# A change to a kernel

A Trainium2 kernel in raw Bass. Each change is traced through the code before it is run; then its result is given, and at the end why.

## The inputs

From the reference program:

~~~python
kernel_name = 'mk_vit_tower_d1_tok_img1024_r4_437778'
~~~

The reference program's inputs, by name, type and shape:

~~~text
x: float32 [16, 256, 64, 2]
L0_tok_log_dt: float32 [256]
L0_tok_inv_A_real: float32 [256, 64]
L0_tok_A_imag: float32 [256, 64]
L0_tok_B_ri: float32 [256, 64, 2]
L0_attn_Wq: float32 [256, 256]
L0_attn_bq: float32 [256]
L0_attn_Wk: float32 [64, 256]
L0_attn_bk: float32 [64]
L0_attn_Wv: float32 [64, 256]
L0_attn_bv: float32 [64]
L0_attn_Wo: float32 [256, 256]
L0_attn_bo: float32 [256]
L0_ffn_Ws1: float32 [256, 128]
L0_ffn_Ws2: float32 [128, 256]
L0_ffn_W1: float32 [8, 256, 128]
L0_ffn_W2: float32 [8, 128, 256]
L0_ffn_Wr: float32 [256, 8]
~~~

## The kernel

This version passes the check below. Parts that the changes do not touch are left out, as marked.

~~~python
from contextlib import ExitStack
import numpy as np
import concourse.bass as bass
from concourse import mybir
F32 = mybir.dt.float32
BF16 = mybir.dt.bfloat16
I32 = mybir.dt.int32
ACT = mybir.ActivationFunctionType
ALU = mybir.AluOpType
AX = mybir.AxisListType
P = 128
CH, SEQ, NS = 16, 256, 64
D = 256
TT = SEQ // P
A_N, B_N = 4, 64
NH, NKV, HD = 16, 4, 16
GQ = NH // NKV
QK_COLS = (NH + NKV) * HD
QKV = QK_COLS + NKV * HD
COL = 32
STACK = 6 * HD
KROWS = STACK + 3
UNITS = NH // 2
SCALE = 1.0 / float(np.sqrt(HD))
EPS = 1e-5
FF = 128
NE = 8
GH = 8
GROUPS = P // GH
GC = 2 * GH * B_N
class Batch:
    def __init__(self, base, half, shift):
        self.n = base + shift if isinstance(base, int) else base + shift
        self.static = isinstance(base, int)
        self.parity = shift % 2 if not self.static else self.n % 2
        self.half = half + shift // 2 if not self.static else self.n // 2
        self.back = lambda k: Batch(base, half, shift - k)
    @property
    def real(self):
        return not self.static or 0 <= self.n < CH
    def index(self):
        return slice(self.n, self.n + 1) if self.static else bass.ds(self.n, 1)
def steps(eng, step):
    for s in range(-2, 2):
        step(Batch(s, None, 0))
    with eng.Fori(1, CH // 2 - 2) as i:
        for par in range(2):
            step(Batch(2 * i, i, par))
    for s in range(CH - 4, CH + 2):
        step(Batch(s, None, 0))
def vit_block_kernel(nc, xh, log_dt, inv_a, a_imag, b_ri, wqkv, bqkv, wo, bo, ws1, ws2, w1, w2, wr,
                     cos_t, sin_t, ident_d, out):
    with ExitStack() as ctx:
        def sb(name, shape, dt=F32):
            return ctx.enter_context(nc.sbuf_tensor(name, shape, dt))
        def sem(name):
            return ctx.enter_context(nc.semaphore(name))
        h_feat = sb("h_feat", [P, CH, A_N, P])
        h_all = sb("h_all", [P, CH, TT, D])
        region = sb("region", [P, 8192])
        arena = sb("arena", [P, 12032])
        x2_keep = nc.dram_tensor("x2_keep", [CH, P, 2 * SEQ], F32, kind="Internal").ap()
# ... lines 63 to 90 left out
        neg_max = sb("neg_max", [P, TT, NKV, GQ])
        neg_max_t = sb("neg_max_t", [NH, SEQ])
        max_rest = sb("max_rest", [NH, SEQ])
        max_parts = [sb(f"max_parts{i}", [NH, 3, SEQ], BF16) for i in range(2)]
        ctx_sum = sb("ctx_sum", [P, TT, GQ, NKV])
        ctx_n = sb("ctx_n", [P, TT, NKV, GQ, HD])
        hid_relu = sb("hid_relu", [FF, SEQ])
        hid = sb("hid", [FF, SEQ])
        logits = sb("logits", [P, CH, TT * NE])
        pk = arena[:, 0:4608].rearrange("p (m r h) -> p m r h", m=9, r=2)
        ea = arena[:, 4608:6656].rearrange("p (m h) -> p m h", m=8)
        eb = arena[:, 6656:8704].rearrange("p (m h) -> p m h", m=8)
        da = arena[:, 8704:9728].rearrange("p (m h) -> p m h", m=A_N)
        db = arena[:, 9728:10752].rearrange("p (m h) -> p m h", m=A_N)
        hall_flat = h_all[:].rearrange("p c t f -> p (c t f)")
        ca = hall_flat[:, 0:4096].rearrange("p (c h) -> p c h", c=CH)
        cb = hall_flat[:, 4096:8192].rearrange("p (c h) -> p c h", c=CH)
        pe8 = region[:, 0:4608].rearrange("p (m r h) -> p m r h", m=9, r=2)
        pd = region[:, 4608:6656].rearrange("p (m r h) -> p m r h", m=4, r=2)
        prod = [[region[:, (4 * i + k) * GC:(4 * i + k + 1) * GC] for k in range(4)] for i in range(2)]
        hf_flat = h_feat[:].rearrange("p c a t -> p (c a t)")
        tmp_r = hf_flat[:, 0:2048].rearrange("p (m r h) -> p m r h", m=4, r=2)
        tmp_i = hf_flat[:, 2048:4096].rearrange("p (m r h) -> p m r h", m=4, r=2)
        dmat = hf_flat[:, 4096:6144].rearrange("p (m r h) -> p m r h", m=4, r=2)
        small = hf_flat[:, 6144:8192].rearrange("p (k h) -> p k h", k=8)
        par_sb = arena[:, 10752:12032].rearrange("p (k h) -> p k h", k=5)
        q_max, q_exp = ([region[:, 2048 * (2 * k + i):2048 * (2 * k + i + 1)].bitcast(BF16)
                         .rearrange("p (n t) -> p n t", n=NH) for i in range(2)] for k in range(2))
        k_max, k_exp = ([arena[:, 512 * (2 * k + i):512 * (2 * k + i + 1)].bitcast(BF16)
                         .rearrange("p (j t) -> p j t", j=NKV) for i in range(2)] for k in range(2))
        probs = [arena[:, 2048 + 2048 * i:2048 + 2048 * (i + 1)].rearrange("p (j f) -> p j f", j=NKV)
                 for i in range(2)]
        xn, x_t, xn2, ctx_t, x2_t0, x2_t1 = (arena[:, o:o + 512].rearrange("p (k t) -> p k t", k=2)
                                             for o in range(6144, 9216, 512))
        x2_t = [x2_t0, x2_t1]
        ctx_raw = arena[:, 9216:10240].rearrange("p (g t) -> p g t", g=GQ)
        w1_e = arena[:, 0:2 * FF].rearrange("p (k f) -> p k f", k=2)
        w2_e = arena[:, 256:256 + D]
# ... lines 129 to 131 left out
        top1, top2, n_top, exp_gap, gate = (route[:, tiles * k:tiles * (k + 1)] for k in range(5))
        is_top = arena[:, 2048:2048 + tiles * NE].rearrange("p (t e) -> p t e", e=NE)
        others = arena[:, 2304:2304 + tiles * NE].rearrange("p (t e) -> p t e", e=NE)
        weight = arena[:, 2560:2560 + tiles * NE]
        any_gate = sb("any_gate", [P, 2])
        routed_n = sb("routed_n", [1, 1], I32)
        max_ps = ctx.enter_context(nc.psum_tensor("max_ps", [P, 2, 512], F32))
        exp_ps = ctx.enter_context(nc.psum_tensor("exp_ps", [P, 2, 512], F32))
        ctx_ps = [ctx.enter_context(nc.psum_tensor(f"ctx_ps{i}", [P, 512], F32)) for i in range(2)]
        misc = [ctx.enter_context(nc.psum_tensor(f"misc{i}", [P, 512], F32)) for i in range(2)]
        ld_par, ld_c, ld_w, ld_id = sem("ld_par"), sem("ld_c"), sem("ld_w"), sem("ld_id")
        exp_par = sem("exp_par")
        chain = sem("chain")
        pow_e, pow_d = sem("pow_e"), sem("pow_d")
        forms = sem("forms")
        made = sem("made")
        gen_mm, gen_ev = sem("gen_mm"), sem("gen_ev")
        ident_cast = sem("ident_cast")
        consts = sem("consts")
        FILLS = ["t1", "t4a", "t4b", "t2", "qkv0", "qkv1", "t5", "wo", "down", "router", "q00", "q01",
                 "t6", "up", "mt", "q10", "q11", "k01"]
        shift_of = dict(t1=2, down=-2, t4a=-1, t4b=-1, router=-2, t2=2, qkv0=2, qkv1=2, t5=-1, wo=-1,
                        q00=2, q01=2, q10=2, q11=2, k01=2, t6=-1, up=-1, mt=1)
        filled = {k: sem(f"filled_{k}") for k in FILLS}
        taken = {k: sem(f"taken_{k}") for k in FILLS}
# ... lines 157 to 178 left out
        def settle(eng):
            eng.wait_ge(ld_id, 16)
        def if_routed(eng):
            eng.wait_ge(counted, 1)
            rows = eng.value_load(routed_n[0:1, 0:1], min_val=0, max_val=P)
            return eng.If(rows > 0)
        def before(name, s):
            at = FILLS.index(name)
            for k in range(2, 2 * len(FILLS) + 1, 2):
                i = at - k
                other = FILLS[i % len(FILLS)]
                b = s.back(-(i // len(FILLS)) - shift_of[other])
                if b.real:
                    return other, b
            return None, None
        @block.sync
        def _(sp):
            sp.dma_start(par_sb[:, 0, :], log_dt.to_broadcast([P, SEQ])).then_inc(ld_par, 16)
            for half in range(2):
                rows = slice(64 * half, 64 * half + 64)
                sp.dma_start(par_sb[rows, 1, :], inv_a).then_inc(ld_par, 16)
                sp.dma_start(par_sb[rows, 2, :], a_imag).then_inc(ld_par, 16)
                sp.dma_start(par_sb[rows, 3:5, :], b_ri.rearrange("r n h -> n r h")).then_inc(ld_par, 16)
            sp.dma_start(ca, xh.rearrange("r n c h -> (r n) c h")).then_inc(ld_c, 16)
            for half in range(2):
                sp.dma_start(cb[64 * half:64 * half + 64], xh[1 - half]).then_inc(ld_c, 16)
            sp.dma_start(ident[:], ident_d).then_inc(ld_id, 16)
            sp.dma_start(wqkv_sb[:], wqkv.rearrange("(k p) n -> p k n", p=P)).then_inc(ld_w, 16)
            sp.dma_start(wo_sb[:], wo.rearrange("(k p) n -> p k n", p=P)).then_inc(ld_w, 16)
            sp.dma_start(ws1_sb[:], ws1.rearrange("(k p) n -> p k n", p=P)).then_inc(ld_w, 16)
            sp.dma_start(ws2_sb[:], ws2).then_inc(ld_w, 16)
            sp.dma_start(wr_sb[:], wr.rearrange("(k p) n -> p k n", p=P)).then_inc(ld_w, 16)
            sp.dma_start(bqkv_sb[:], bqkv.to_broadcast([P, QKV])).then_inc(ld_w, 16)
            sp.dma_start(bo_sb[:], bo.to_broadcast([P, D])).then_inc(ld_w, 16)
            sp.dma_start(cos_sb[:], cos_t.rearrange("(t p) d -> p t d", p=P)).then_inc(ld_w, 16)
            sp.dma_start(sin_sb[:], sin_t.rearrange("(t p) d -> p t d", p=P)).then_inc(ld_w, 16)
            def load_slice(b):
                if b.static and b.n < 2:
                    sp.wait_ge(gen_ev, GROUPS)
                else:
                    sp.wait_ge(filled["t1"], b.n - 1)
                sp.dma_start(h_slice[b.parity][:], h_feat[:, b.index()].rearrange("p c a t -> p (c a) t")) \
                    .then_inc(sliced[b.parity], 16)
# ... lines 222 to 255 left out
                        sp.dma_start(x2_e.rearrange("p k t -> p (k t)"),
                                     x2_keep[bass.ds(c, 1)].rearrange("c p f -> p (c f)")).then_inc(ex_x, 16)
                sp.wait_ge(ex_add, NE * CH + 1)
                sp.dma_start(out.rearrange("c (t p) f -> p (c t) f", p=P),
                             h_all[:].rearrange("p c t f -> p (c t) f")).then_inc(ex_out, 16)
                sp.wait_ge(ex_out, 16)
        @block.tensor
        def _(pe):
            def generate(half):
                r1, r2, l1, l2 = (prod[half][k].rearrange("p (h t m) -> p h t m", h=GH, t=2) for k in range(4))
                for h in range(GH):
                    pairs = [(r1, l1), (r1, l2), (r2, l1), (r2, l2)]
                    for n, (r, l) in enumerate(pairs):
                        for t in range(2):
                            last = pe.matmul(misc[half][64 * t:64 * t + 64, 64 * h:64 * h + 64],
                                             r[:, h, t, :], l[:, h, t, :], start=(n == 0), stop=(n == 3))
                last.then_inc(gen_mm, 1)
            def group(g, half):
                pe.wait_ge(made, 4 * g + 4)
                if not (isinstance(g, int) and g < 2):
                    pe.wait_ge(gen_ev, g - 1)
                generate(half)
            for g in range(2):
                group(g, g)
            with pe.Fori(1, GROUPS // 2) as i:
                for half in range(2):
                    group(2 * i + half, half)
            pe.wait_ge(ld_id, 16)
            pe.wait_ge(ident_cast, 1)
            pe.wait_ge(ld_w, 16 * 9)
            pe.wait_ge(gen_ev, GROUPS)
            def bank(name, s):
                other, b = before(name, s)
                if other:
                    pe.wait_ge(taken[other], b.n + 1)
                return misc[FILLS.index(name) % 2]
            def transpose_tiles(dst, src):
                for t in range(TT):
                    for k in range(2):
                        last = pe.transpose(dst[:, 256 * k + P * t:256 * k + P * (t + 1)],
                                            src[:, t, P * k:P * (k + 1)], ident[:])
                return last
            def heads_of(u):
                return [(j * GQ + u // 2, j, i) for i, j in enumerate((2 * (u % 2), 2 * (u % 2) + 1))]
# ... lines 300 to 328 left out
            def values(b, g):
                if not b.real:
                    return
                pe.wait_ge(exp_done, UNITS * b.n + 2 * g + 2)
                if g % 2 == 0 and not (b.static and b.n == 0):
                    pe.wait_ge(ctx_out[g // 2], b.n)
                for t in range(TT):
                    for j in range(NKV):
                        last = pe.matmul(ctx_ps[g // 2][COL * j:COL * (j + 1), SEQ * (g % 2):SEQ * (g % 2 + 1)],
                                         v_exp[b.parity][:, t, j, :], probs[g % 2][:, j, SEQ * t:SEQ * (t + 1)],
                                         start=(t == 0), stop=(t == TT - 1))
                last.then_inc(pv_mm, 1)
# ... lines 341 to 459 left out
            with if_routed(pe):
                with pe.Fori(0, NE) as e:
                    with pe.Fori(0, CH) as c:
# ... lines 463 to 466 left out
                        for k in range(2):
                            last = pe.matmul(misc[0][:, 0:SEQ], w1_e[:, k, :], x2_e[:, k, :], start=(k == 0),
                                             stop=(k == 1))
                        last.then_inc(ex_up, 1)
                        pe.wait_ge(ex_hid, n + 1)
                        for t in range(TT):
                            last = pe.matmul(misc[1][:, D * t:D * (t + 1)], hid[:, P * t:P * (t + 1)], w2_e,
                                             start=True, stop=True)
                        last.then_inc(ex_down, 1)
        @block.scalar
        def _(act):
            act.wait_ge(ld_par, 16 * 7)
            act.activation(par_sb[:, 0:2, :], par_sb[:, 0:2, :], ACT.Exp).then_inc(exp_par, 1)
            lo, hi = slice(0, 64), slice(64, 128)
            act.wait_ge(pow_e, 1)
            act.copy(ea[lo], pe8[lo, 0:8, 0, :]).then_inc(forms, 1)
            act.copy(ea[hi], pe8[hi, 0:8, 1, :]).then_inc(forms, 1)
            act.mul(eb[lo], pe8[lo, 0:8, 1, :], -1.0).then_inc(forms, 1)
            act.copy(eb[hi], pe8[hi, 0:8, 0, :]).then_inc(forms, 1)
            act.wait_ge(pow_d, 1)
            act.copy(da[lo], dmat[lo, :, 0, :]).then_inc(forms, 1)
            act.mul(da[hi], dmat[hi, :, 0, :], -1.0).then_inc(forms, 1)
            act.mul(db, dmat[:, :, 1, :], -1.0).then_inc(forms, 1)
            def group(g, half):
                act.wait_ge(gen_mm, g + 1)
                dst = h_feat[:, :, :, g * GH:(g + 1) * GH] if isinstance(g, int) else \
                    h_feat[:, :, :, bass.ds(g * GH, GH)]
                act.copy(dst.rearrange("p c a h -> p h (c a)"),
                         misc[half][:].rearrange("p (h m) -> p h m", h=GH)).then_inc(gen_ev, 1)
            with act.Fori(0, GROUPS // 2) as i:
                for half in range(2):
                    group(2 * i + half, half)
            def take(name, s):
# ... lines 500 to 507 left out
                elif name == "t2":
                    if not (b.static and b.n == 0):
                        act.wait_ge(filled["qkv1"], b.n)
                    act.copy(x_t[:].rearrange("p k t -> p (k t)"), src[:]).then_inc(taken[name], 1)
                elif name in ("q00", "q01", "q10", "q11"):
                    t, half = int(name[1]), int(name[2])
# ... lines 514 to 519 left out
                elif name == "k01":
                    act.copy(k_max[b.parity][0:KROWS].rearrange("p j t -> p (j t)"),
                             src[:].bitcast(BF16)[0:KROWS]).then_inc(taken[name], 1)
                elif name == "t5":
                    if not (b.static and b.n == 0):
                        act.wait_ge(filled["wo"], b.n)
                    act.copy(ctx_t[:].rearrange("p k t -> p (k t)"), src[:]).then_inc(taken[name], 1)
                elif name == "t6":
                    if not (b.static and b.n < 2):
                        act.wait_ge(filled["router"], b.n - 1)
                        act.wait_ge(kept[b.parity], 16 * b.half)
                    act.copy(x2_t[b.parity][:].rearrange("p k t -> p (k t)"), src[:]).then_inc(taken[name], 1)
                elif name == "up":
                    if not (b.static and b.n == 0):
                        act.wait_ge(squared, b.n)
                    act.activation(hid_relu[:], src[:, 0:SEQ], ACT.Relu).then_inc(taken[name], 1)
            def exponentials(s, u):
                if not s.real:
                    return
                act.wait_ge(exp_mm, UNITS * s.n + u + 1)
                g, half = u // 2, u % 2
                if half == 0 and not (s.static and 4 * s.n + g < 2):
                    act.wait_ge(pv_mm, 4 * s.n + g - 1)
                act.activation(probs[g % 2][:, 2 * half:2 * half + 2, :], exp_ps[:], ACT.Exp, scale=SCALE) \
                    .then_inc(exp_done, 1)
            def move_operands(b):
                if not b.real:
                    return
                for name in ("q00", "q01", "q10", "q11", "k01", "qkv1"):
                    act.wait_ge(taken[name], b.n + 1)
                if not (b.static and b.n < 2):
                    act.wait_ge(pv_mm, 4 * (b.n - 1))
                act.dma_start(q_exp[b.parity][0:STACK], q_max[b.parity][0:STACK]).then_inc(copied[b.parity], 16)
                act.dma_start(k_exp[b.parity][0:KROWS], k_max[b.parity][0:KROWS]).then_inc(copied[b.parity], 16)
                act.dma_start(v_exp[b.parity][:], v_max[b.parity][:]).then_inc(copied[b.parity], 16)
# ... lines 555 to 574 left out
            steps(act, step)
            act.wait_ge(gaps, 1)
            act.activation(exp_gap, top2, ACT.Exp).then_inc(gap_exp, 1)
            with if_routed(act):
                with act.Fori(0, NE * CH) as n:
                    act.wait_ge(ex_up, n + 1)
                    act.activation(hid_relu[:], misc[0][:, 0:SEQ], ACT.Relu).then_inc(ex_relu, 1)
        @block.gpsimd
        def _(pool):
            pool.memset(eps_pow[:], -0.5).then_inc(consts, 1)
            pool.memset(k_parts[:, :, :, STACK:KROWS], 1.0).then_inc(consts, 1)
            for i in range(2):
                pool.memset(v_max[i][:], 0.0).then_inc(consts, 1)
            pool.memset(zeros[:], 0.0).then_inc(consts, 1)
            pool.memset(eps_tile[:], EPS).then_inc(consts, 1)
            pool.wait_ge(consts, 6)
            for i in range(2):
                pool.memset(v_max[i][:, :, :, HD:HD + 1], 1.0).then_inc(consts, 1)
            pool.wait_ge(consts, 8)
            pool.wait_ge(ld_w, 16 * 9)
            pool.wait_ge(ld_id, 16)
            pool.tensor_copy(ident_b[:], ident[:]).then_inc(ident_cast, 1)
            def inverse_std(b, k, ag, ve, rs, used):
                pool.wait_ge(ag, 2 * b.n + 2)
                if not (b.static and b.n == 0):
                    pool.wait_ge(used, b.n)
                pool.tensor_tensor(var_eps[k][:], mean_var[k][:, :, 1], eps_tile[:], ALU.add).then_inc(ve, 1)
                pool.wait_ge(ve, b.n + 1)
                pool.tensor_tensor(rstd[k][:], var_eps[k][:], eps_pow[:], ALU.pow).then_inc(rs, 1)
            def rope(b, t):
# ... lines 605 to 616 left out
                half = HD // 2
                def table(tab, lo, hi):
                    return tab[:, t:t + 1, lo:hi].to_broadcast([P, n, hi - lo])
                pool.tensor_tensor(rc, heads, table(cos_sb, 0, HD), ALU.mult).then_inc(rope_m, 1)
                pool.tensor_tensor(rs_[:, :, 0:half], pairs[:, :, :, 1], table(sin_sb, 0, half), ALU.mult) \
                    .then_inc(rope_m, 1)
# ... lines 623 to 625 left out
                if not (b.static and b.n == 0):
                    pool.wait_ge(filled[f"q{t}1"], b.n)
                    pool.wait_ge(filled["k01"], b.n)
                def heads_at(m, lo, n):
                    return m[:, HD * lo:HD * (lo + n)].rearrange("p (n o d) -> p n o d", n=n, o=1)
                qs = q_parts[:, t].rearrange("p n (k d) -> p n k d", k=6)
# ... lines 632 to 636 left out
                done = 8 * (2 * b.n + t)
                pool.tensor_tensor(qs[:, :, 0:3], wide(c_q, 3), wide(s_q, 3), ALU.add).then_inc(part_m, 1)
                pool.tensor_tensor(ks[:, :, 0:4:3], wide(c_k, 2), wide(s_k, 2), ALU.add).then_inc(part_m, 1)
                pool.tensor_tensor(ks[:, :, 5:6], c_k, s_k, ALU.add).then_inc(part_m, 1)
                pool.tensor_tensor(roped_sb[:], rope_c[:], rope_s[:], ALU.add).then_inc(part_m, 1)
                pool.wait_ge(part_m, done + 4)
                pool.tensor_tensor(qs[:, :, 3:5], wide(q, 2), wide(qs[:, :, 0:1], 2), ALU.subtract) \
                    .then_inc(part_m, 1)
                pool.tensor_tensor(ks[:, :, 1:5:3], wide(k, 2), wide(ks[:, :, 0:1], 2), ALU.subtract) \
                    .then_inc(part_m, 1)
                pool.tensor_tensor(c_q, q, qs[:, :, 0:1], ALU.subtract).then_inc(part_m, 1)
                pool.tensor_tensor(c_k, k, ks[:, :, 0:1], ALU.subtract).then_inc(part_m, 1)
                pool.wait_ge(part_m, done + 8)
                pool.tensor_tensor(ks[:, :, 2:3], c_k, ks[:, :, 1:2], ALU.subtract).then_inc(parted, 1)
                pool.tensor_tensor(qs[:, :, 5:6], c_q, qs[:, :, 3:4], ALU.subtract).then_inc(parted, 1)
            def split_max(b):
                pool.wait_ge(taken["mt"], b.n + 1)
                if not (b.static and b.n < 2):
                    pool.wait_ge(max_row[b.parity], 48 * b.half)
                m = max_parts[b.parity]
                pool.tensor_tensor(m[:, 0, :], neg_max_t[:], zeros[:], ALU.add).then_inc(mpart_m, 1)
                pool.wait_ge(mpart_m, 3 * b.n + 1)
                pool.tensor_tensor(max_rest[:], neg_max_t[:], m[:, 0, :], ALU.subtract).then_inc(mpart_m, 1)
                pool.wait_ge(mpart_m, 3 * b.n + 2)
                pool.tensor_tensor(m[:, 1, :], max_rest[:], zeros[:], ALU.add).then_inc(mpart_m, 1)
                pool.wait_ge(mpart_m, 3 * b.n + 3)
                pool.tensor_tensor(m[:, 2, :], max_rest[:], m[:, 1, :], ALU.subtract).then_inc(mparted, 1)
            def step(s):
                b = s.back(-2)
                if b.real:
# ... lines 667 to 669 left out
                    pool.tensor_tensor(h, h, bo_sb[:].rearrange("p (o f) -> p o f", o=1).to_broadcast([P, TT, D]),
                                       ALU.add).then_inc(bias_in, 1)
                    rope(b, 0)
                if s.back(1).real:
                    inverse_std(s.back(1), 1, ag2, ve2, rs2, xn2_done)
                if b.real:
                    rope(b, 1)
                b = s.back(-1)
                if b.real:
                    split_max(b)
            steps(pool, step)
        @block.vector
        def _(dve):
            links = [0]
            def link(ins):
                links[0] += 1
                ins.then_inc(chain, 1)
                dve.wait_ge(chain, links[0])
            log_p, a_p, im_p, br_p, bi_p = (par_sb[:, k, :] for k in range(5))
            half_dt, na, b_, one_a, den, s_, s2 = (small[:, k, :] for k in range(7))
            dve.wait_ge(ld_par, 16 * 7)
            dve.wait_ge(exp_par, 1)
            link(dve.tensor_scalar(half_dt, log_p, 0.5, None, ALU.mult))
            link(dve.tensor_tensor(na, a_p, half_dt, ALU.mult))
            link(dve.tensor_tensor(b_, im_p, half_dt, ALU.mult))
            link(dve.tensor_scalar(one_a, na, 1.0, None, ALU.add))
            link(dve.tensor_tensor(s2, b_, b_, ALU.mult))
            link(dve.tensor_tensor(den, one_a, one_a, ALU.mult))
            link(dve.tensor_tensor(den, den, s2, ALU.add))
            link(dve.reciprocal(one_a, den))
            link(dve.tensor_tensor(s_, na, na, ALU.mult))
            link(dve.tensor_tensor(s_, s_, s2, ALU.add))
            link(dve.tensor_scalar(s_, s_, -1.0, 1.0, ALU.mult, ALU.add))
            link(dve.tensor_tensor(pk[:, 1, 0, :], s_, one_a, ALU.mult))
            link(dve.scalar_tensor_tensor(out=pk[:, 1, 1, :], in0=b_, scalar=2.0, in1=one_a,
                                          op0=ALU.mult, op1=ALU.mult))
            for fam in (pk, pe8, pd):
                link(dve.memset(fam[:, 0, 0, :], 1.0))
                link(dve.memset(fam[:, 0, 1, :], 0.0))
            def cmul(dst, many, one, m):
                shape = [P, m, 2, SEQ]
                re = one[:, 0:1, :].rearrange("p (m r) h -> p m r h", m=1).to_broadcast(shape)
                im = one[:, 1:2, :].rearrange("p (m r) h -> p m r h", m=1).to_broadcast(shape)
                link(dve.tensor_tensor(tmp_r[:, 0:m], many, re, ALU.mult))
                link(dve.tensor_tensor(tmp_i[:, 0:m], many, im, ALU.mult))
                link(dve.tensor_tensor(dst[:, :, 0, :], tmp_r[:, 0:m, 0, :], tmp_i[:, 0:m, 1, :], ALU.subtract))
                link(dve.tensor_tensor(dst[:, :, 1, :], tmp_r[:, 0:m, 1, :], tmp_i[:, 0:m, 0, :], ALU.add))
            def powers(fam):
                cmul(fam[:, 2:3], fam[:, 1:2], fam[:, 1], 1)
                cmul(fam[:, 3:5], fam[:, 1:3], fam[:, 2], 2)
                cmul(fam[:, 5:9], fam[:, 1:5], fam[:, 4], 4)
            powers(pk)
            link(dve.tensor_copy(pe8[:, 1], pk[:, 8]))
            powers(pe8)
            dve.engine_nop().then_inc(pow_e, 1)
            link(dve.tensor_copy(pd[:, 1], pe8[:, 8]))
            link(dve.tensor_scalar(par_sb[:, 3:5, :], par_sb[:, 3:5, :], 2.0, None, ALU.mult))
            cmul(pd[:, 2:3], pd[:, 1:2], pd[:, 1], 1)
            cmul(pd[:, 3:4], pd[:, 2:3], pd[:, 1], 1)
            cmul(dmat, pd, par_sb[:, 3:5, :], 4)
            dve.engine_nop().then_inc(pow_d, 1)
            dve.wait_ge(forms, 7)
            dve.wait_ge(ld_c, 16 * 3)
            def group(g, half):
                if not (isinstance(g, int) and g < 2):
                    dve.wait_ge(gen_mm, g - 1)
                hs = slice(g * 2 * GH, (g + 1) * 2 * GH) if isinstance(g, int) else bass.ds(g * 2 * GH, 2 * GH)
                n = 2 * GH
                for k, (x, y) in enumerate(((ea, pk[:, 0:8, 0, :]), (eb, pk[:, 0:8, 1, :]))):
                    xs = x[:, :, hs].rearrange("p (m o) h -> p h m o", o=1).to_broadcast([P, n, 8, 8])
                    ys = y[:, :, hs].rearrange("p (o m) h -> p h o m", o=1).to_broadcast([P, n, 8, 8])
                    dve.tensor_tensor(prod[half][k].rearrange("p (h i j) -> p h i j", h=n, i=8), xs, ys,
                                      ALU.mult).then_inc(made, 1)
                for k, (x, y) in enumerate(((ca, da), (cb, db))):
                    xs = x[:, :, hs].rearrange("p (c o) h -> p h c o", o=1).to_broadcast([P, n, CH, A_N])
                    ys = y[:, :, hs].rearrange("p (o m) h -> p h o m", o=1).to_broadcast([P, n, CH, A_N])
                    dve.tensor_tensor(prod[half][2 + k].rearrange("p (h c a) -> p h c a", h=n, c=CH), xs, ys,
                                      ALU.mult).then_inc(made, 1)
            for g in range(2):
                group(g, g)
            with dve.Fori(1, GROUPS // 2) as i:
                for half in range(2):
                    group(2 * i + half, half)
            dve.wait_ge(ld_w, 16 * 9)
            dve.wait_ge(consts, 8)
            def statistics(b, k, src, st, ag):
                for t in range(TT):
                    dve.bn_stats(stats[k][:, t, :], src[:, t, :]).then_inc(st, 1)
                dve.wait_ge(st, 2 * b.n + 2)
                if not (b.static and b.n == 0):
                    dve.wait_ge([xn_done, xn2_done][k], b.n)
                dve.memset(carrier[:], 0.0)
                for t in range(TT):
                    dve.bn_aggr(mean_var[k][:, t, :], stats[k][:, t, :]).then_inc(ag, 1)
            def normalize(b, k, dst, src, rs, done):
                dve.wait_ge(rs, b.n + 1)
                for t in range(TT):
                    last = dve.tensor_scalar(dst[:, t, :], src[:, t, :], mean_var[k][:, t, 0:1],
                                             rstd[k][:, t:t + 1], ALU.subtract, ALU.mult)
                last.then_inc(done, 1)
            def tokens_of(b):
                return h_all[:, b.index()].rearrange("p c t f -> p (c t) f")
            def row_max(s, u):
                b = s.back(-1)
                if not b.real:
                    return
                g, half = u // 2, u % 2
                dve.wait_ge(max_mm, UNITS * b.n + u + 1)
                if u == 0 and not (b.static and b.n == 0):
                    dve.wait_ge(filled["mt"], b.n)
                dve.tensor_reduce(neg_max[:, :, 2 * half:2 * half + 2, g].rearrange("p t j -> p j t"),
                                  max_ps[:].rearrange("p j (t k) -> p j t k", t=TT), AX.X, ALU.max,
                                  negate=True).then_inc(max_red, 1)
            def take_ctx(b, half):
                if not b.real:
                    return
                dve.wait_ge(pv_mm, 4 * b.n + 2 * half + 2)
                if not (b.static and b.n == 0):
                    dve.wait_ge(filled["t4b"], b.n)
                dve.tensor_copy(ctx_raw[:, 2 * half:2 * half + 2, :].rearrange("p g t -> p (g t)"),
                                ctx_ps[half][:]).then_inc(ctx_out[half], 1)
            def take(name, s):
# ... lines 792 to 802 left out
                elif name in ("t4a", "t4b"):
# ... lines 804 to 810 left out
                    dve.tensor_tensor(ctx_n[:, t].rearrange("p j g d -> p g j d"), heads[:, :, :, 0:HD], inv,
                                      ALU.mult).then_inc(taken[name], 1)
                elif name in ("qkv0", "qkv1"):
                    t = int(name[-1])
# ... lines 815 to 819 left out
                    dve.tensor_tensor(v_max[b.parity][:, t, :, 0:HD],
                                      src[:, QK_COLS:QKV].rearrange("p (j d) -> p j d", j=NKV),
                                      bqkv_sb[:, QK_COLS:QKV].rearrange("p (j d) -> p j d", j=NKV),
                                      ALU.add).then_inc(taken[name], 1)
                elif name == "router":
                    dve.tensor_copy(logits[:, b.index(), :].rearrange("p c e -> p (c e)"), src[:, 0:TT * NE]) \
                        .then_inc(taken[name], 1)
                elif name == "mt":
                    if not (b.static and b.n == 0):
                        dve.wait_ge(mparted, b.n)
                    dve.tensor_copy(neg_max_t[:], src[0:NH, 0:SEQ]).then_inc(taken[name], 1)
            def square(b):
                if not b.real:
                    return
                dve.wait_ge(taken["up"], b.n + 1)
                if not (b.static and b.n == 0):
                    dve.wait_ge(filled["down"], b.n)
                dve.tensor_tensor(hid[:], hid_relu[:], hid_relu[:], ALU.mult).then_inc(squared, 1)
            def step(s):
                pre, post = s.back(-2), s.back(1)
# ... lines 840 to 886 left out
            link(dve.tensor_scalar(n_top, n_top, 1.0, None, ALU.is_equal))
            dve.tensor_tensor(top2, top2, top1, ALU.subtract).then_inc(gaps, 1)
            dve.wait_ge(gap_exp, 1)
            link(dve.tensor_scalar(exp_gap, exp_gap, 1.0, None, ALU.add))
# ... lines 891 to 897 left out
            with if_routed(dve):
# ... lines 899 to 901 left out
                with dve.Fori(0, NE) as e:
                    with dve.Fori(0, CH) as c:
                        n = e * CH + c
                        dve.wait_ge(ex_relu, n + 1)
                        dve.tensor_tensor(hid[:], hid_relu[:], hid_relu[:], ALU.mult).then_inc(ex_hid, 1)
                        dve.wait_ge(ex_down, n + 1)
                        for t in range(TT):
                            h = h_all[:, bass.ds(c, 1), t, :].rearrange("p c f -> p (c f)")
                            ins = dve.scalar_tensor_tensor(
                                out=h, in0=misc[1][:, D * t:D * (t + 1)],
                                scalar=weight[:, bass.ds(c * (TT * NE) + e + t * NE, 1)], in1=h,
                                op0=ALU.mult, op1=ALU.add)
                        ins.then_inc(ex_add, 1)
def kernel(**inputs):
    import numpy as _np
# ... lines 917 to 919 left out
    def pair_order(a):
        return a.reshape(*a.shape[:-1], 2, 128).swapaxes(-1, -2).reshape(a.shape)
# ... lines 922 to 946 left out
    for name, a in arrays.items():
        a = _np.ascontiguousarray(a)
        names[f"in_{name}"] = a
        args.append(nc.dram_tensor(f"in_{name}", a.shape, _mybir.dt.from_np(a.dtype), kind="ExternalInput").ap())
    out = nc.dram_tensor("out_0", (CH, SEQ, D), _mybir.dt.float32, kind="ExternalOutput").ap()
# ... lines 952 to 955 left out
~~~

## The check

Each version is built for the chip and then run in the instruction-level simulator with its race detector on. The run must end, and the outputs must be finite and agree with the reference within bounds. A version can fail by a data race, a semaphore race, a deadlock, NaN or inf, wrong values, a read of memory that it has not written, or a refusal by the build. The simulator fills memory that was never written with NaN and refuses most reads of bytes that still belong to an earlier tile. The race detector takes semaphore waits and drains, with what follows from them, as order. Queue order serves between TensorE's matmuls and transposes, except in the row-tile case below; on another engine it does not order a compute instruction's write after an earlier compute instruction's read, whatever the distance. It also counts as data races, when nothing orders them, two engines on one PSUM bank and 32-partition quadrant, reads included; two matmuls from different row tiles of one tiling mode into one bank and quadrant; and two Pool instructions in which different Q7 cores both read or both write the same 16 partitions, the cores being counted from each operand's start partition. A wait on an engine's compute instruction covers its earlier compute instructions. Most reads of SBUF or PSUM bytes last written under another tensor's name are refused, padding included.

## Change 1, to the kernel above

~~~diff
--- before.py
+++ after.py
@@ -97,23 +97,20 @@
         hid_relu = sb("hid_relu", [FF, SEQ])
         hid = sb("hid", [FF, SEQ])
         logits = sb("logits", [P, CH, TT * NE])
-        pk = arena[:, 0:4608].rearrange("p (m r h) -> p m r h", m=9, r=2)
-        ea = arena[:, 4608:6656].rearrange("p (m h) -> p m h", m=8)
-        eb = arena[:, 6656:8704].rearrange("p (m h) -> p m h", m=8)
-        da = arena[:, 8704:9728].rearrange("p (m h) -> p m h", m=A_N)
-        db = arena[:, 9728:10752].rearrange("p (m h) -> p m h", m=A_N)
+        def family(m, at, src):
+            return src[:, at:at + 512 * m].rearrange("p (m r h) -> p m r h", m=m, r=2)
+        low = family(8, 0, arena)
+        high = family(8, 4096, arena)
+        gain = family(A_N, 8192, arena)
+        par_sb = arena[:, 10240:11520].rearrange("p (k h) -> p k h", k=5)
         hall_flat = h_all[:].rearrange("p c t f -> p (c t f)")
         ca = hall_flat[:, 0:4096].rearrange("p (c h) -> p c h", c=CH)
         cb = hall_flat[:, 4096:8192].rearrange("p (c h) -> p c h", c=CH)
-        pe8 = region[:, 0:4608].rearrange("p (m r h) -> p m r h", m=9, r=2)
-        pd = region[:, 4608:6656].rearrange("p (m r h) -> p m r h", m=4, r=2)
         prod = [[region[:, (4 * i + k) * GC:(4 * i + k + 1) * GC] for k in range(4)] for i in range(2)]
         hf_flat = h_feat[:].rearrange("p c a t -> p (c a t)")
-        tmp_r = hf_flat[:, 0:2048].rearrange("p (m r h) -> p m r h", m=4, r=2)
-        tmp_i = hf_flat[:, 2048:4096].rearrange("p (m r h) -> p m r h", m=4, r=2)
-        dmat = hf_flat[:, 4096:6144].rearrange("p (m r h) -> p m r h", m=4, r=2)
-        small = hf_flat[:, 6144:8192].rearrange("p (k h) -> p k h", k=8)
-        par_sb = arena[:, 10752:12032].rearrange("p (k h) -> p k h", k=5)
+        squares = family(5, 0, hf_flat)
+        tmp_re, tmp_im, tmp_sq = family(4, 2560, hf_flat), family(4, 4608, hf_flat), family(1, 6656, hf_flat)
+        small = region[:, 0:2304].rearrange("p (k h) -> p k h", k=9)
         q_max, q_exp = ([region[:, 2048 * (2 * k + i):2048 * (2 * k + i + 1)].bitcast(BF16)
                          .rearrange("p (n t) -> p n t", n=NH) for i in range(2)] for k in range(2))
         k_max, k_exp = ([arena[:, 512 * (2 * k + i):512 * (2 * k + i + 1)].bitcast(BF16)
@@ -139,12 +136,12 @@
         exp_ps = ctx.enter_context(nc.psum_tensor("exp_ps", [P, 2, 512], F32))
         ctx_ps = [ctx.enter_context(nc.psum_tensor(f"ctx_ps{i}", [P, 512], F32)) for i in range(2)]
         misc = [ctx.enter_context(nc.psum_tensor(f"misc{i}", [P, 512], F32)) for i in range(2)]
-        ld_par, ld_c, ld_w, ld_id = sem("ld_par"), sem("ld_c"), sem("ld_w"), sem("ld_id")
+        ld_dt, ld_par, ld_c, ld_w, ld_id = (sem(f"ld_{n}") for n in ("dt", "par", "c", "w", "id"))
         exp_par = sem("exp_par")
+        firsts = sem("firsts")
         chain = sem("chain")
-        pow_e, pow_d = sem("pow_e"), sem("pow_d")
-        forms = sem("forms")
-        made = sem("made")
+        multiplied = sem("multiplied")
+        summed = sem("summed")
         gen_mm, gen_ev = sem("gen_mm"), sem("gen_ev")
         ident_cast = sem("ident_cast")
         consts = sem("consts")
@@ -193,7 +190,7 @@
             return None, None
         @block.sync
         def _(sp):
-            sp.dma_start(par_sb[:, 0, :], log_dt.to_broadcast([P, SEQ])).then_inc(ld_par, 16)
+            sp.dma_start(par_sb[:, 0, :], log_dt.to_broadcast([P, SEQ])).then_inc(ld_dt, 16)
             for half in range(2):
                 rows = slice(64 * half, 64 * half + 64)
                 sp.dma_start(par_sb[rows, 1, :], inv_a).then_inc(ld_par, 16)
@@ -262,16 +259,16 @@
         @block.tensor
         def _(pe):
             def generate(half):
-                r1, r2, l1, l2 = (prod[half][k].rearrange("p (h t m) -> p h t m", h=GH, t=2) for k in range(4))
+                r, l1, l2 = (prod[half][k].rearrange("p (h t m) -> p h t m", h=GH, t=2) for k in (0, 2, 3))
                 for h in range(GH):
-                    pairs = [(r1, l1), (r1, l2), (r2, l1), (r2, l2)]
-                    for n, (r, l) in enumerate(pairs):
+                    for n, l in enumerate((l1, l2)):
                         for t in range(2):
                             last = pe.matmul(misc[half][64 * t:64 * t + 64, 64 * h:64 * h + 64],
-                                             r[:, h, t, :], l[:, h, t, :], start=(n == 0), stop=(n == 3))
+                                             r[:, h, t, :], l[:, h, t, :], start=(n == 0), stop=(n == 1))
                 last.then_inc(gen_mm, 1)
             def group(g, half):
-                pe.wait_ge(made, 4 * g + 4)
+                pe.wait_ge(multiplied, 4 * g + 4)
+                pe.wait_ge(summed, g + 1)
                 if not (isinstance(g, int) and g < 2):
                     pe.wait_ge(gen_ev, g - 1)
                 generate(half)
@@ -475,18 +472,8 @@
                         last.then_inc(ex_down, 1)
         @block.scalar
         def _(act):
-            act.wait_ge(ld_par, 16 * 7)
-            act.activation(par_sb[:, 0:2, :], par_sb[:, 0:2, :], ACT.Exp).then_inc(exp_par, 1)
-            lo, hi = slice(0, 64), slice(64, 128)
-            act.wait_ge(pow_e, 1)
-            act.copy(ea[lo], pe8[lo, 0:8, 0, :]).then_inc(forms, 1)
-            act.copy(ea[hi], pe8[hi, 0:8, 1, :]).then_inc(forms, 1)
-            act.mul(eb[lo], pe8[lo, 0:8, 1, :], -1.0).then_inc(forms, 1)
-            act.copy(eb[hi], pe8[hi, 0:8, 0, :]).then_inc(forms, 1)
-            act.wait_ge(pow_d, 1)
-            act.copy(da[lo], dmat[lo, :, 0, :]).then_inc(forms, 1)
-            act.mul(da[hi], dmat[hi, :, 0, :], -1.0).then_inc(forms, 1)
-            act.mul(db, dmat[:, :, 1, :], -1.0).then_inc(forms, 1)
+            act.wait_ge(ld_par, 16 * 6)
+            act.activation(par_sb[:, 1, :], par_sb[:, 1, :], ACT.Exp).then_inc(exp_par, 1)
             def group(g, half):
                 act.wait_ge(gen_mm, g + 1)
                 dst = h_feat[:, :, :, g * GH:(g + 1) * GH] if isinstance(g, int) else \
@@ -581,6 +568,12 @@
                     act.activation(hid_relu[:], misc[0][:, 0:SEQ], ACT.Relu).then_inc(ex_relu, 1)
         @block.gpsimd
         def _(pool):
+            lo, hi = slice(0, P // 2), slice(P // 2, P)
+            firsts_of = ((slice(0, P), low, (1.0, 0.0)), (lo, high, (1.0, 0.0)), (hi, high, (0.0, -1.0)))
+            for k, (rows, fam, value) in enumerate(firsts_of):
+                for r in range(2):
+                    pool.memset(fam[rows, 0, r, :], value[r]).then_inc(firsts, 1)
+                pool.wait_ge(firsts, 2 * k + 2)
             pool.memset(eps_pow[:], -0.5).then_inc(consts, 1)
             pool.memset(k_parts[:, :, :, STACK:KROWS], 1.0).then_inc(consts, 1)
             for i in range(2):
@@ -681,70 +674,113 @@
         @block.vector
         def _(dve):
             links = [0]
-            def link(ins):
+            def put(ins):
                 links[0] += 1
                 ins.then_inc(chain, 1)
-                dve.wait_ge(chain, links[0])
+                return links[0]
+            def link(ins):
+                dve.wait_ge(chain, put(ins))
+            lo, hi = slice(0, P // 2), slice(P // 2, P)
             log_p, a_p, im_p, br_p, bi_p = (par_sb[:, k, :] for k in range(5))
-            half_dt, na, b_, one_a, den, s_, s2 = (small[:, k, :] for k in range(7))
-            dve.wait_ge(ld_par, 16 * 7)
+            half_dt, na, b_, one_a, den, s_, s2, whole, rest = (small[:, k, :] for k in range(9))
+            power_bits = den.bitcast(I32)
+            magic, ln2_hi = 12582912.0, 0.693359375
+            ln2_lo = float(np.log(2.0)) - ln2_hi
+            dve.wait_ge(ld_dt, 16)
+            link(dve.tensor_scalar(log_p, log_p, -87.0, 88.0, ALU.max, ALU.min))
+            link(dve.tensor_scalar(whole, log_p, float(1 / np.log(2.0)), magic, ALU.mult, ALU.add))
+            link(dve.tensor_scalar(whole, whole, magic, None, ALU.subtract))
+            link(dve.scalar_tensor_tensor(out=rest, in0=whole, scalar=-ln2_hi, in1=log_p, op0=ALU.mult, op1=ALU.add))
+            link(dve.scalar_tensor_tensor(out=rest, in0=whole, scalar=-ln2_lo, in1=rest, op0=ALU.mult, op1=ALU.add))
+            put(dve.tensor_scalar(power_bits, whole, 127.0, float(2 ** 23), ALU.add, ALU.mult))
+            factorial = [1.0, 1.0, 2.0, 6.0, 24.0, 120.0, 720.0, 5040.0]
+            link(dve.tensor_scalar(half_dt, rest, 1 / factorial[7], None, ALU.mult))
+            for k in range(6, 0, -1):
+                link(dve.scalar_tensor_tensor(out=half_dt, in0=half_dt, scalar=1 / factorial[k], in1=rest,
+                                              op0=ALU.add, op1=ALU.mult))
+            link(dve.scalar_tensor_tensor(out=half_dt, in0=half_dt, scalar=1.0, in1=den, op0=ALU.add, op1=ALU.mult))
+            link(dve.tensor_scalar(half_dt, half_dt, 0.5, None, ALU.mult))
+            dve.wait_ge(ld_par, 16 * 6)
+            put(dve.tensor_tensor(b_, im_p, half_dt, ALU.mult))
             dve.wait_ge(exp_par, 1)
-            link(dve.tensor_scalar(half_dt, log_p, 0.5, None, ALU.mult))
             link(dve.tensor_tensor(na, a_p, half_dt, ALU.mult))
-            link(dve.tensor_tensor(b_, im_p, half_dt, ALU.mult))
+            put(dve.tensor_tensor(s2, b_, b_, ALU.mult))
             link(dve.tensor_scalar(one_a, na, 1.0, None, ALU.add))
-            link(dve.tensor_tensor(s2, b_, b_, ALU.mult))
+            put(dve.tensor_tensor(s_, na, na, ALU.mult))
             link(dve.tensor_tensor(den, one_a, one_a, ALU.mult))
+            put(dve.tensor_tensor(s_, s_, s2, ALU.add))
             link(dve.tensor_tensor(den, den, s2, ALU.add))
+            put(dve.tensor_scalar(s_, s_, -1.0, 1.0, ALU.mult, ALU.add))
             link(dve.reciprocal(one_a, den))
-            link(dve.tensor_tensor(s_, na, na, ALU.mult))
-            link(dve.tensor_tensor(s_, s_, s2, ALU.add))
-            link(dve.tensor_scalar(s_, s_, -1.0, 1.0, ALU.mult, ALU.add))
-            link(dve.tensor_tensor(pk[:, 1, 0, :], s_, one_a, ALU.mult))
-            link(dve.scalar_tensor_tensor(out=pk[:, 1, 1, :], in0=b_, scalar=2.0, in1=one_a,
+            put(dve.tensor_tensor(low[:, 1, 0, :], s_, one_a, ALU.mult))
+            link(dve.scalar_tensor_tensor(out=low[:, 1, 1, :], in0=b_, scalar=2.0, in1=one_a,
                                           op0=ALU.mult, op1=ALU.mult))
-            for fam in (pk, pe8, pd):
-                link(dve.memset(fam[:, 0, 0, :], 1.0))
-                link(dve.memset(fam[:, 0, 1, :], 0.0))
-            def cmul(dst, many, one, m):
+            def square(dst, z):
+                put(dve.tensor_tensor(tmp_sq[:, 0], z, z, ALU.mult))
+                done = put(dve.scalar_tensor_tensor(out=dst[:, 1, :], in0=z[:, 0, :], scalar=2.0, in1=z[:, 1, :],
+                                                    op0=ALU.mult, op1=ALU.mult))
+                dve.wait_ge(chain, done - 1)
+                return put(dve.tensor_tensor(dst[:, 0, :], tmp_sq[:, 0, 0, :], tmp_sq[:, 0, 1, :], ALU.subtract))
+            def product(dst, many, one):
+                m = many.shape[1]
                 shape = [P, m, 2, SEQ]
                 re = one[:, 0:1, :].rearrange("p (m r) h -> p m r h", m=1).to_broadcast(shape)
                 im = one[:, 1:2, :].rearrange("p (m r) h -> p m r h", m=1).to_broadcast(shape)
-                link(dve.tensor_tensor(tmp_r[:, 0:m], many, re, ALU.mult))
-                link(dve.tensor_tensor(tmp_i[:, 0:m], many, im, ALU.mult))
-                link(dve.tensor_tensor(dst[:, :, 0, :], tmp_r[:, 0:m, 0, :], tmp_i[:, 0:m, 1, :], ALU.subtract))
-                link(dve.tensor_tensor(dst[:, :, 1, :], tmp_r[:, 0:m, 1, :], tmp_i[:, 0:m, 0, :], ALU.add))
-            def powers(fam):
-                cmul(fam[:, 2:3], fam[:, 1:2], fam[:, 1], 1)
-                cmul(fam[:, 3:5], fam[:, 1:3], fam[:, 2], 2)
-                cmul(fam[:, 5:9], fam[:, 1:5], fam[:, 4], 4)
-            powers(pk)
-            link(dve.tensor_copy(pe8[:, 1], pk[:, 8]))
-            powers(pe8)
-            dve.engine_nop().then_inc(pow_e, 1)
-            link(dve.tensor_copy(pd[:, 1], pe8[:, 8]))
-            link(dve.tensor_scalar(par_sb[:, 3:5, :], par_sb[:, 3:5, :], 2.0, None, ALU.mult))
-            cmul(pd[:, 2:3], pd[:, 1:2], pd[:, 1], 1)
-            cmul(pd[:, 3:4], pd[:, 2:3], pd[:, 1], 1)
-            cmul(dmat, pd, par_sb[:, 3:5, :], 4)
-            dve.engine_nop().then_inc(pow_d, 1)
-            dve.wait_ge(forms, 7)
+                put(dve.tensor_tensor(tmp_re[:, 0:m], many, re, ALU.mult))
+                link(dve.tensor_tensor(tmp_im[:, 0:m], many, im, ALU.mult))
+                put(dve.tensor_tensor(dst[:, :, 0, :], tmp_re[:, 0:m, 0, :], tmp_im[:, 0:m, 1, :], ALU.subtract))
+                return put(dve.tensor_tensor(dst[:, :, 1, :], tmp_re[:, 0:m, 1, :], tmp_im[:, 0:m, 0, :], ALU.add))
+            there = lambda count: dve.wait_ge(chain, count)
+            w8, w16, w32, w64, w128 = (squares[:, k] for k in range(5))
+            dve.wait_ge(firsts, 6)
+            there(square(low[:, 2], low[:, 1]))
+            w4_at = square(low[:, 4], low[:, 2])
+            w3_at = product(low[:, 3:4], low[:, 1:2], low[:, 2])
+            there(w4_at)
+            w8_at = square(w8, low[:, 4])
+            there(w3_at)
+            product(low[:, 5:8], low[:, 1:4], low[:, 4])
+            there(w8_at)
+            w16_at = square(w16, w8)
+            put(dve.tensor_copy(high[lo, 1], w8[lo]))
+            put(dve.tensor_copy(high[hi, 1, 0, :], w8[hi, 1, :]))
+            put(dve.tensor_scalar(high[hi, 1, 1, :], w8[hi, 0, :], -1.0, None, ALU.mult))
+            put(dve.tensor_scalar(gain[lo, 0, 0, :], br_p[lo], 2.0, None, ALU.mult))
+            put(dve.tensor_scalar(gain[hi, 0, 0, :], br_p[hi], -2.0, None, ALU.mult))
+            high1_at = put(dve.tensor_scalar(gain[:, 0, 1, :], bi_p, -2.0, None, ALU.mult))
+            there(w16_at)
+            w32_at = square(w32, w16)
+            there(high1_at)
+            high3_at = product(high[:, 2:4], high[:, 0:2], w16)
+            there(w32_at)
+            w64_at = square(w64, w32)
+            there(high3_at)
+            product(high[:, 4:8], high[:, 0:4], w32)
+            there(w64_at)
+            link(dve.tensor_scalar(w64[lo, 1, :], w64[lo, 1, :], -1.0, None, ALU.mult))
+            w128_at = square(w128, w64)
+            gain1_at = product(gain[:, 1:2], gain[:, 0:1], w64)
+            there(w128_at)
+            there(gain1_at)
+            there(product(gain[:, 2:4], gain[:, 0:2], w128))
             dve.wait_ge(ld_c, 16 * 3)
             def group(g, half):
                 if not (isinstance(g, int) and g < 2):
                     dve.wait_ge(gen_mm, g - 1)
                 hs = slice(g * 2 * GH, (g + 1) * 2 * GH) if isinstance(g, int) else bass.ds(g * 2 * GH, 2 * GH)
                 n = 2 * GH
-                for k, (x, y) in enumerate(((ea, pk[:, 0:8, 0, :]), (eb, pk[:, 0:8, 1, :]))):
-                    xs = x[:, :, hs].rearrange("p (m o) h -> p h m o", o=1).to_broadcast([P, n, 8, 8])
-                    ys = y[:, :, hs].rearrange("p (o m) h -> p h o m", o=1).to_broadcast([P, n, 8, 8])
-                    dve.tensor_tensor(prod[half][k].rearrange("p (h i j) -> p h i j", h=n, i=8), xs, ys,
-                                      ALU.mult).then_inc(made, 1)
-                for k, (x, y) in enumerate(((ca, da), (cb, db))):
-                    xs = x[:, :, hs].rearrange("p (c o) h -> p h c o", o=1).to_broadcast([P, n, CH, A_N])
-                    ys = y[:, :, hs].rearrange("p (o m) h -> p h o m", o=1).to_broadcast([P, n, CH, A_N])
-                    dve.tensor_tensor(prod[half][2 + k].rearrange("p (h c a) -> p h c a", h=n, c=CH), xs, ys,
-                                      ALU.mult).then_inc(made, 1)
+                for r in range(2):
+                    xs = high[:, :, r, hs].rearrange("p (m o) h -> p h m o", o=1).to_broadcast([P, n, 8, 8])
+                    ys = low[:, :, r, hs].rearrange("p (o m) h -> p h o m", o=1).to_broadcast([P, n, 8, 8])
+                    dve.tensor_tensor(prod[half][r].rearrange("p (h i j) -> p h i j", h=n, i=8), xs, ys,
+                                      ALU.mult).then_inc(multiplied, 1)
+                for r, c in enumerate((ca, cb)):
+                    xs = c[:, :, hs].rearrange("p (c o) h -> p h c o", o=1).to_broadcast([P, n, CH, A_N])
+                    ys = gain[:, :, r, hs].rearrange("p (o m) h -> p h o m", o=1).to_broadcast([P, n, CH, A_N])
+                    dve.tensor_tensor(prod[half][2 + r].rearrange("p (h c a) -> p h c a", h=n, c=CH), xs, ys,
+                                      ALU.mult).then_inc(multiplied, 1)
+                dve.wait_ge(multiplied, 4 * g + 2)
+                dve.tensor_tensor(prod[half][0], prod[half][0], prod[half][1], ALU.subtract).then_inc(summed, 1)
             for g in range(2):
                 group(g, g)
             with dve.Fori(1, GROUPS // 2) as i:
~~~

### Trace

1. Hunks in order.
- Layout: `low`, `high`, `gain`, `par_sb` in `arena`; `squares` and temporaries in `h_feat`; `small` moves from `h_feat` to `region[:, 0:2304]`.
- Semaphores: `ld_dt`, `firsts`, `multiplied`, `summed` added; `pow_e`, `pow_d`, `forms`, `made` removed.
- SP: the `log_dt` load signals `ld_dt`.
- PE: two matmul pairs per head into `misc[half]`; waits on `multiplied` and `summed`.
- ACT: Exp of `par_sb[:, 1]` only; copies and their waits removed.
- Pool: six memsets of power 0.
- DVE: polynomial exp, power chain with `put`/`link`, new group products and a subtract.

2. Layout, in elements. `low` 0:4096, `high` 4096:8192, `gain` 8192:10240, `par_sb` 10240:11520, inside 12032. `squares` 0:2560, `tmp_re` 2560:4608, `tmp_im` 4608:6656, `tmp_sq` 6656:7168. All disjoint, no new tensor. `small` overlaps `prod[0][0..2]`, under the same name `region`. Its last reads precede a `link`, and the final `there(product(...))` precedes group 0, so the overlap is ordered. ACT overwrites `h_feat` after `gen_mm`, which follows `multiplied`, hence after the temporaries' last use.

3. Load counts. `ld_par` now gets 2×3 DMAs, total 96, and ACT and DVE wait for the full 96. `ld_dt` has one DMA, wait 16. DVE reads `a_p` after `exp_par`. Each wait is a full count.

4. Pool memsets. k=0: `low[:, 0, 0]`, `low[:, 0, 1]`, wait 2. k=1: rows 0:64 of `high`, wait 4. k=2: rows 64:128, wait 6. Do different cores write the same 16 partitions? Counting from the start partition, k=2 puts core 0 on partitions 64–79, where k=0 used core 4; the waits at 2 and 4 lie between. Within a pair the mapping is identical. The next memsets start at partition 0 and follow `pool.wait_ge(firsts, 6)`. DVE waits `firsts` 6 before `product(..., high[:, 0:2], ...)` and the group reads of `low[:, 0]`.

5. Polynomial exp. Adding and subtracting 1.5·2^23 rounds `whole` to an integer n in −126..127. (n+127)·2^23 ≤ 254·2^23 < 2^31 is exact in fp32 and converts to int32; read as `den` it is 2^n. Horner: start r/7!, then (h+1/k!)·r for k=6..1 gives r+r²/2+…+r⁷/7!; (h+1)·2^n is exp. The `put` of `power_bits` is covered by the next `link`. `den` is rewritten only after several links. The rational part: each `put` is followed by a `link` before its result is read; `s_ = s_+s2` follows the link on `den`, which covers `s_` and `s2`. Formulas for `low[:, 1]` equal the old ones.

6. Chain values, with c the count after `low[:, 1]`.
- `square(low2, low1)`: c+1..c+3, inner wait c+1 covers `tmp_sq`; `there` c+3.
- `square(low4, low2)`: c+4..c+6. `product(low3)`: c+7, link c+8, c+9, c+10.
- `there(c+6)`: already passed; raw waits are monotone `>=` on one producer.
- `square(w8, low4)`: writes `tmp_sq` at c+11; its last read c+6 is covered. Ends c+13.
- `there(c+10)`; `product(low5:8)` writes `tmp_re`, read at c+9, c+10: covered. Reads `low[1:4]`, `low4`: covered. c+14, link c+15, c+16, c+17.
- `square(w16, w8)`: c+18..c+20, inner wait c+18; `tmp_sq` read c+13 lies under link c+15.
- Six puts c+21..c+26, of which the first three read `w8` (c+13).
- `there(c+20)`; `square(w32)` c+27..29, inner wait c+27. `product(high2:4)` c+30, link c+31, ..c+33; earlier `tmp` reads c+16, c+17 covered.
- `square(w64)` c+34..36, `tmp_sq` read c+29 under c+31. `there(c+33)`; `product(high4:8)` c+37, link c+38, c+39, c+40.
- `link` negate c+41 covers c+40 and `w64`. `square(w128)` c+42..44; product c+45, link c+46, ..c+48; `there(c+48)`; final product, waited in full.
Every reuse of a temporary has a wait past its last read.

7. Values, right factor. Old: `r1+r2` on lo = Re(E)Re(P) − Im(E)Im(P) = Re(EP); on hi = Im(E)Re(P)+Re(E)Im(P) = Im(EP), with E=w^(8i), P=w^j. New: high0·Re(P) − high1·Im(P). On lo `high` = E, giving Re(EP). On hi it needs (Im E, −Re E) = −i·E, since −i(a+bi) = b − ai. Power 0 is (0, −1) and power 1 is (Im w8, −Re w8), both matching. Complex products by w16 and w32 keep the factor −i: indices 2,3 and 4..7. Equal to the old value.

8. Values, left factor. Old D = 2B·w^(64a); lo: (`da`,`db`) = (Re D, −Im D) = conj(D); hi: (−Re D, −Im D) = −D. New `gain[0]`: lo (2br, −2bi) = conj(2B); hi (−2br, −2bi) = −2B. `w64` on lo is conjugated before `w128` is squared, so lo carries conj(w64), conj(w128), hi the plain powers. `high4:8` uses `w32`, untouched by the negation. `gain[1]`, `gain[2:4]` follow. The sum (r1+r2)(l1+l2) is preserved; indexing `(h i j)` and `(h c a)` is unchanged.

9. Group loop. DVE group g writes four products (`multiplied` 4g+1..4g+4), waits 4g+2, subtracts, `summed` g+1. g=0: wait 2; g=7: 30; g=15: 62. PE waits 4g+4 and g+1: 64 and 16 at the end. Can group g+2 overwrite `prod[half][1]` before the subtract of g has read it? It waits `gen_mm` g+1, incremented by PE group g, which waited `summed` g+1. That transitive order closes it, and PE's reads too. Can the wait 4g+2 be met by other increments? Only DVE increments `multiplied`, in order.

10. PSUM flags. Per head: `start` on n=0 for t=0 (partitions 0:64) and t=1 (64:128), accumulate on n=1. The Trainium skill, PSUM — Partial Sum Buffer, states that `first_mm` clears bits, not data, over bank × written quadrants. The two t groups use different quadrants, and head h finishes before head h+1 starts. All operands span 128 partitions, one row tile.

11. Removed waits. ACT lost `pow_e`/`pow_d`; its first later action waits `gen_mm`. Later reuse of `arena` and `region` follows `gen_ev` = GROUPS, downstream of all DVE group reads, of `firsts` and of `ld_par`. Parts of `step`, `take` and `fill` are left out.

12. Legality. Single-input ops on hi have input and output at partition 64. Two-input ops start at partition 0. Group patterns have three free dims, `product` operands likewise `[P, m, 2, SEQ]`. The fp32-in, int32-out `tensor_scalar` uses arithmetic ops; the Trainium skill, VectorE: DVE Perf Modes, states compute is fp32, and the value is exactly representable. The local `square(dst, z)` is redefined as `square(b)` only after its last call. ACT now needs no Copy before Exp of note.

13. Weighing. No race, count mismatch or value error was found. The riskiest new access is the overwrite of `prod[half][1]` after the subtract's read, closed by `dve.wait_ge(gen_mm, g - 1)` through `pe.wait_ge(summed, g + 1)`. Residual risks are the int32 conversion and rounding differences in the power chain. The forecast is a pass.

Verdict before the run: it passes the check (chance of passing: 85 in 100).

### Result

The version passed the check.

## Why change 1 passed

A near version failed with a data race:

~~~text
RaceCondition: Serialization hazard (Pool instruction with Q7 core 4 writing SBUF partitions 64-79 then Pool instruction with Q7 core 0 writing SBUF partitions 64-79): the earlier instruction is Pool instruction #6 and engine Pool is only synchronized with Pool instructions through #4 when the current instruction issues; two Q7 cores both reading, or both writing, the same 16 SBUF partitions at the same time can corrupt data and hang the Pool engine (seen on trn2 hardware). Make the Pool engine wait for the earlier instruction's completion before it issues the current one.
Earlier instruction:
[cut]
~~~

From that version to this one:

~~~diff
--- before.py
+++ after.py
@@ -570,7 +570,9 @@
         def _(pool):
             lo, hi = slice(0, P // 2), slice(P // 2, P)
-            for rows, fam, value in ((slice(0, P), low, (1.0, 0.0)), (lo, high, (1.0, 0.0)), (hi, high, (0.0, -1.0))):
+            firsts_of = ((slice(0, P), low, (1.0, 0.0)), (lo, high, (1.0, 0.0)), (hi, high, (0.0, -1.0)))
+            for k, (rows, fam, value) in enumerate(firsts_of):
                 for r in range(2):
                     pool.memset(fam[rows, 0, r, :], value[r]).then_inc(firsts, 1)
+                pool.wait_ge(firsts, 2 * k + 2)
             pool.memset(eps_pow[:], -0.5).then_inc(consts, 1)
             pool.memset(k_parts[:, :, :, STACK:KROWS], 1.0).then_inc(consts, 1)
~~~

The fragile place is the new Pool memsets of power 0. The race detector's rule, given in the message and the check, forbids two Q7 cores writing the same 16 partitions without a wait or an explicit drain, whatever the bytes; cores count from the operand's start partition. The pair on `hi` starts at partition 64, so core 0 writes partitions 64–79. The `low` pair before it and the memsets after it, from `pool.memset(eps_pow[:], -0.5)` on, start at partition 0, where core 4 owns 64–79 in any operand that spans them.

`pool.wait_ge(firsts, 2 * k + 2)` closes both sides: 2 and 4 complete the earlier pairs before the `hi` pair issues, and 6 completes the `hi` pair before the next memsets.

The near version lacks that line and failed: core 4 on 64–79 (instruction #6), then core 0, with Pool synchronized only through #4. The message does not name the tensors; #6 is likely a `low` memset and the current instruction a `hi` one. The Trainium skill, GPSIMD Engine Reference, states that consecutive Pool instructions are no barrier between cores, so queue order does not serve.

The original kernel's memsets all start at partition 0 and share one mapping. On VectorE, the `chain` waits guard each temporary, and `summed` with `gen_mm` guards `prod[half][1]`. A chip run: not run.

The trace in hindsight. The forecast was right. Step 4 decided it: it counted cores from the start partition, found core 0 against core 4 on partitions 64–79, and closed it with the waits at 2, 4 and 6. Step 13 ranked the `prod[half][1]` overwrite as riskiest; the near run points at the Pool memsets. The counts hold on recount: `ld_par` 96, chain c+1 to c+48 with the final product at c+49 to c+52, PE waits 64 and 16. The last sentence of step 12 has no support in the code: the original ACT block already ran its first `ACT.Exp` before any copy, and the change leaves the `act.copy` in `group` ahead of `exponentials`; it did not bear on the result. Step 11 rested partly on left-out `step`, `take` and `fill`; step 4 assumed full-partition shapes for the later memsets, whose declarations are not printed. The pass settles the int32 conversion and the rounding doubt for the simulator only.

To carry over. When a change adds Pool instructions whose operand starts at a partition other than 0, count the Q7 cores from that start partition and check for a completion wait against the Pool instructions before and after that touch the same partitions, even in different tensors.
